# Multi-scale image and text token fusion with linear attention and routed experts

A Trainium2 kernel in raw Bass, and a series of changes to it. Each change is traced through the code, then its result is given.

The kernel tokenises images at three levels, joins the text tokens, runs attention and a dense MLP, and then sends each of 576 tokens to two of 32 experts. The vector engine turns the gate scores into `sched`, which holds a block count and a first block per expert, and into `dest`, the two rows of `ydram` where each token's results will lie. Blocks of 64 slots pass through a pipeline: gpsimd writes `distance`, the vector engine turns it into `onehot`, the tensor engine gathers and multiplies, the scalar engine applies Gelu, the vector engine writes `by`, and the sync engine stores `by` to `ydram`. Counting semaphores order the steps, chiefly `s_dist`, `s_hot_b`, `s_gb`, `s_by` and `s_ys`. After the last store gpsimd gathers rows into `picked_y`, and the vector engine weights them into the output.

## The inputs

The reference program's inputs, by name, type and shape:

~~~text
x: float32 [2, 3, 64, 64]
txt: float32 [2, 32, 192]
L0_tok_W0: float32 [64, 48]
L0_tok_b0: float32 [64]
L0_tok_W1: float32 [64, 192]
L0_tok_b1: float32 [64]
L0_tok_W2: float32 [64, 768]
L0_tok_b2: float32 [64]
L0_tok_Wf: float32 [192, 192]
L0_tok_bf: float32 [192]
L0_tok_idx0: int32 [4096]
L0_tok_idx1: int32 [1024]
L0_tok_idx2: int32 [256]
L0_attn_qkv_w: float32 [192, 576]
L0_attn_qkv_b: float32 [576]
L0_attn_proj_w: float32 [192, 192]
L0_attn_proj_b: float32 [192]
L0_attn_fc1_w: float32 [192, 768]
L0_attn_fc1_b: float32 [768]
L0_attn_fc2_w: float32 [768, 192]
L0_attn_fc2_b: float32 [192]
L0_attn_ln1_w: float32 [192]
L0_attn_ln1_b: float32 [192]
L0_attn_ln2_w: float32 [192]
L0_attn_ln2_b: float32 [192]
L0_ffn_gate_w: float32 [32, 192]
L0_ffn_W1: float32 [32, 192, 512]
L0_ffn_b1: float32 [32, 512]
L0_ffn_W2: float32 [32, 512, 512]
L0_ffn_b2: float32 [32, 512]
L0_ffn_W3: float32 [32, 512, 64]
L0_ffn_b3: float32 [32, 64]
L0_ffn_Wl: float32 [32, 64, 192]
L0_ffn_bl: float32 [32, 192]
~~~

## The kernel

This version passes the check below. Parts that the changes do not touch are left out, as marked.

~~~python
from contextlib import ExitStack
import concourse.bass as bass
from concourse import mybir
ALU = mybir.AluOpType
ACT = mybir.ActivationFunctionType
AX_X = mybir.AxisListType.X
F32 = mybir.dt.float32
BF16 = mybir.dt.bfloat16
I32 = mybir.dt.int32
U32 = mybir.dt.uint32
NBATCH, CH, IMG = 2, 3, 64
TXT = 32
EMB = 64
D = 192
NIMG = IMG * IMG // 16
NTOK = NIMG + TXT
HEAD = 16
HID = 768
E = 32
EHID, BOT = 512, 64
LEVELS = ((1, 5, 6), (2, 3, 24), (4, 1, 96))
TC = 96
NC = NBATCH * NTOK // TC
CPB = NTOK // TC
NT = NBATCH * NTOK
DH = D // 2
SLOTS = 64
MAXJ = NT // SLOTS
MAXB = 2 * NT // SLOTS + E
SHARED = 11520
WBUF = 8
NQ = 42
GROUPS = [(4 * g, min(4, NQ - 4 * g)) for g in range(11)]
PAIRS = [(2 * i, 0 if i < 16 else 1 if i < 20 else 2) for i in range(21)]
def dram_views(a):
    x = a["x"]
    v = {}
    v["x0"] = x.rearrange("b c y (h w) -> (y h) (b c) w", h=2)
    v["x1"] = x.rearrange("b c (p i) (h w) -> h p (b c) i w", i=2, h=4)
    v["x2"] = x.rearrange("b c (p i) (h w) -> h p (b c) i w", i=4, h=8)
    v["i0"] = a["L0_tok_idx0"].rearrange("(t p g) -> p t g", t=2, p=128)
    v["i1"] = a["L0_tok_idx1"].rearrange("(p k) -> p k", k=8)
    v["i2"] = a["L0_tok_idx2"].rearrange("(p k) -> p k", k=2)
    return v
def column(ap):
    return ap.rearrange("(n o) -> n o", o=1)
def row(ap):
    return ap.rearrange("(o n) -> o n", o=1)
def fusion_kernel(nc, a, out):
    ydram = nc.dram_tensor("expert_rows", [MAXB * SLOTS + MAXJ * SLOTS, D], F32, kind="Internal").ap()
    dv = dram_views(a)
    out_chunks = out.rearrange("b (c p) d -> (b c) p d", p=TC)
    with ExitStack() as ctx:
        def sb(name, shape, dt=F32):
            return ctx.enter_context(nc.sbuf_tensor(name, shape, dt))
        def sem(name):
            return ctx.enter_context(nc.semaphore(name))
# ... lines 58 to 60 left out
            def carve(name, shape):
                n = 1
                for k in shape[1:]:
                    n *= k
                at[0] += n
                assert at[0] <= SHARED, name
                v = shared[0:shape[0], at[0] - n:at[0]]
                if len(shape) == 3:
                    return v.rearrange("p (a b) -> p a b", b=shape[2])
                return v.rearrange("p (a b c) -> p a b c", b=shape[2], c=shape[3]) if len(shape) == 4 else v
# ... lines 71 to 73 left out
        bank = [ctx.enter_context(nc.psum_tensor(f"bank{i}", [128, 512], F32)) for i in range(8)]
        ident = sb("ident", [128, 128]); ident_bf = sb("ident_bf", [128, 128], BF16)
        iota_slot = sb("iota_slot", [128, MAXJ * SLOTS + SLOTS])
        iota_lo = iota_slot[:, 0:32]
        neg_part = sb("neg_part", [128, 1])
# ... lines 79 to 127 left out
        ewl = [sb(f"ewl_{s}", [BOT + 1, D]) for s in range(WBUF)]
        zero = sb("zero", [SLOTS, D])
        onehot = routing("onehot", [TC, NC, SLOTS]); distance = routing("distance", [TC, NC, SLOTS])
        bxT = routing("bxT", [DH, 2, SLOTS]); bh1 = routing("bh1", [128, 4, SLOTS]); bh2 = routing("bh2", [128, 4, SLOTS])
        bz = sb("bz", [BOT + 1, SLOTS]); by = routing("by", [SLOTS, D])
        base = an
        picked_y = h1T[0:TC, :, 0:2 * D].rearrange("p c (k d) -> p c k d", k=2)
        s_x = sem("x_loaded"); s_x12 = sem("x12_loaded"); s_idx = sem("idx_loaded")
        s_tw = sem("token_weights_loaded"); s_aw = sem("attn_weights_loaded"); s_txt = sem("text_loaded")
        s_id = sem("identity_built"); s_cst = sem("constants_built"); s_off = sem("hat_offsets_built")
        s_wT = sem("weights_turned"); s_wTc = sem("turned_weights_copied")
        s_hi = sem("hi_ready"); s_bc = sem("hi_spread"); s_hot = sem("hi_onehot_ready"); s_gat = sem("pair_gathered")
        s_pick = sem("pair_picked"); s_xr = sem("x_reordered"); s_hatp = sem("hat_position"); s_hat = sem("hats_built")
        s_fT = sem("features_turned"); s_fTc = sem("features_copied"); s_y = sem("levels_done"); s_yc = sem("levels_copied")
        s_g = sem("level_fused"); s_gc = sem("level_fused_copied"); s_h = sem("h_summed"); s_hc = sem("h_ready")
        s_st = sem("stats_ready"); s_r = sem("rstd_ready"); s_n = sem("normed"); s_nT = sem("normed_turned")
        s_xT = sem("xT_ready"); s_q = sem("q_done"); s_qe = sem("q_exp"); s_qc = sem("q_ready")
        s_kv = sem("kv_done"); s_ke = sem("k_exp"); s_vc = sem("v_ready"); s_kc = sem("k_ready")
        s_kvs = sem("kv_summed"); s_kvc = sem("kv_ready"); s_o = sem("attn_out"); s_oc = sem("attn_out_ready")
        s_pr = sem("proj_done"); s_x2 = sem("x2_ready"); s_base = sem("base_ready")
        s_f1 = sem("fc1_done"); s_f1c = sem("fc1_ready"); s_f2 = sem("fc2_done"); s_h3 = sem("h3_ready")
        s_lg = sem("logits_done"); s_mx = sem("logits_shifted"); s_ex = sem("exp_done"); s_sel = sem("selected")
        s_rk = sem("ranks_done"); s_sched = sem("schedule_ready"); s_bzo = sem("ones_row_set")
        s_dist = sem("block_distance_ready"); s_hot_b = sem("block_onehot_ready"); s_gb = sem("block_gathered"); s_bx = sem("block_x_ready")
        s_w1 = [sem(f"block_w1_done_{g}") for g in range(2)]; s_h1 = sem("block_h1_ready"); s_w2 = [sem(f"block_w2_done_{g}") for g in range(2)]
        s_h2 = sem("block_h2_ready"); s_w3 = sem("block_w3_done"); s_z = sem("block_z_ready")
        s_wl = sem("block_wl_done"); s_by = sem("block_y_ready"); s_ys = sem("block_y_stored")
        s_ed = sem("expert_done"); s_ew = [sem(f"expert_weights_{s}") for s in range(WBUF)]
        s_pk = sem("rows_picked"); s_o1 = sem("weighted"); s_fin = sem("out_ready"); s_zero = sem("zeros_ready"); s_fill = sem("rows_filled"); s_out = sem("out_stored")
        s_dc = sem("vector_chain"); s_pc = sem("pool_chain"); s_ac = sem("scalar_chain"); s_ones = sem("ones_rows")
        block = ctx.enter_context(nc.Block())
        def trips(eng, e):
            n = eng.value_load(sched[0:1, 0, bass.ds(e, 1)], min_val=1, max_val=MAXJ)
            first = eng.value_load(sched[0:1, 1, bass.ds(e, 1)], min_val=0, max_val=MAXB)
            return n, first
        def chained(eng, s):
            count = [0]
            def link(ins):
                count[0] += 1
                ins.then_inc(s, 1)
                eng.wait_ge(s, count[0])
            return link
        def load_expert(sp, e, s):
            def at(name):
                return a[name][bass.ds(e, 1)]
            sp.dma_start(ew1[s][:, :, :], at("L0_ffn_W1").rearrange("o (k p) h -> p (o k) h", p=DH)).then_inc(s_ew[s], 16)
            sp.dma_start(ew2[s][:, :, :], at("L0_ffn_W2").rearrange("o (k p) h -> p (o k) h", p=128)).then_inc(s_ew[s], 16)
            sp.dma_start(ew3[s][:, :, :], at("L0_ffn_W3").rearrange("o (k p) h -> p (o k) h", p=128)).then_inc(s_ew[s], 16)
            sp.dma_start(ewl[s][0:BOT, :], at("L0_ffn_Wl").rearrange("o p h -> (o p) h")).then_inc(s_ew[s], 16)
            sp.dma_start(ewl[s][BOT:BOT + 1, :], at("L0_ffn_bl")).then_inc(s_ew[s], 16)
        @block.sync
        def _(sp):
            sp.dma_start(idx[:, 0:32].rearrange("p (t g) -> p t g", t=2), dv["i0"]).then_inc(s_idx, 16)
            sp.dma_start(idx[:, 32:40], dv["i1"]).then_inc(s_idx, 16)
            sp.dma_start(idx[:, 40:42], dv["i2"]).then_inc(s_idx, 16)
            sp.dma_start(x0[:, :, :], dv["x0"]).then_inc(s_x, 16)
            for i in range(4):
                for bc in range(6):
                    sp.dma_start(x1[i:128:4, bc, :, :], dv["x1"][i, :, bc]).then_inc(s_x12, 16)
            for i in range(8):
                for bc in range(6):
                    sp.dma_start(x2[i:128:8, bc, :, :], dv["x2"][i, :, bc]).then_inc(s_x12, 16)
            for s in range(WBUF):
                load_expert(sp, s, s)
            sp.wait_ge(s_zero, 1)
            sp.dma_start(ydram[E * SLOTS:, :].rearrange("(k p) d -> p k d", p=SLOTS),
                         zero[:, :].unsqueeze(1).to_broadcast([SLOTS, MAXB + MAXJ - E, D])).then_inc(s_fill, 16)
            sp.wait_ge(s_fill, 16)
            sp.wait_ge(s_sched, 1)
            def store_rows(n, first):
                with sp.Fori(0, n) as j:
                    b = sp.snap(first + j)
                    sp.wait_ge(s_by, b + 1)
                    sp.nop(nofuse=True)
                    sp.dma_start(ydram[bass.ds(b * SLOTS, SLOTS), :], by[:, :]).then_inc(s_ys, 16)
            with sp.Fori(0, E // WBUF - 1) as i:
                for s in range(WBUF):
                    e = sp.snap(i * WBUF + s)
                    n, first = trips(sp, e)
                    store_rows(n, first)
                    sp.wait_ge(s_ed, e + 1)
                    sp.nop(nofuse=True)
                    load_expert(sp, e + WBUF, s)
            with sp.Fori(E - WBUF, E) as e:
                n, first = trips(sp, e)
                store_rows(n, first)
            for c in range(NC):
                sp.wait_ge(s_fin, c + 1)
                sp.dma_start(out_chunks[c], an[:, c, :]).then_inc(s_out, 16)
            sp.wait_ge(s_out, 16 * NC)
        @block.gpsimd
        def _(pool):
            link = chained(pool, s_pc)
            link(pool.memset(ident[:, :], 0.0))
            link(pool.affine_select(out=ident[:, :], in_=ident[:, :], compare_op=ALU.not_equal, fill=1.0, base=0,
                                    pattern=[[-1, 128]], channel_multiplier=1))
            pool.tensor_copy(ident_bf[:, :], ident[:, :]).then_inc(s_id, 1)
            pool.iota(neg_part[:, :], [[0, 1]], base=0, channel_multiplier=-1,
                      allow_small_or_imprecise_dtypes=True).then_inc(s_id, 1)
            pool.iota(iota_slot[:, :], [[1, MAXJ * SLOTS + SLOTS]], base=0, channel_multiplier=0,
                      allow_small_or_imprecise_dtypes=True).then_inc(s_id, 1)
            pool.iota(hat_t[:, :, :], [[0, NBATCH], [1, NIMG]], base=0, channel_multiplier=0,
# ... lines 230 to 251 left out
            for i in range(3):
                pool.dma_start(tb[:, i:i + 1], column(a[f"L0_tok_b{i}"])).then_inc(s_tw, 16)
            pool.dma_start(bf_bc[:, :], row(a["L0_tok_bf"]).to_broadcast([TC, D])).then_inc(s_tw, 16)
            for b in range(NBATCH):
                pool.dma_start(h[TC - TXT:TC, CPB * b + CPB - 1, :], a["txt"][b]).then_inc(s_txt, 16)
# ... lines 257 to 265 left out
            for k in range(6):
                pool.dma_start(fc1_b[:, k:k + 1], column(a["L0_attn_fc1_b"][k * 128:(k + 1) * 128])).then_inc(s_aw, 16)
            pool.dma_start(fc2_bc[:, :], row(a["L0_attn_fc2_b"]).to_broadcast([TC, D])).then_inc(s_aw, 16)
            pool.wait_ge(s_st, 1)
            link(pool.tensor_scalar(var_e[:, :], mv[:, :, 1], 1e-5, None, ALU.add))
            link(pool.tensor_tensor(r1[:, :], var_e[:, :], minus_half[0:TC, :], ALU.pow))
            link(pool.tensor_tensor(rt[:, :], r1[:, :], r1[:, :], ALU.mult))
            link(pool.tensor_tensor(rt[:, :], rt[:, :], mv[:, :, 1], ALU.mult))
            link(pool.tensor_scalar(rt[:, :], rt[:, :], 1e-8, None, ALU.add))
            link(pool.tensor_tensor(r2[:, :], rt[:, :], minus_half[0:TC, :], ALU.pow))
            pool.tensor_tensor(r12[:, :], r1[:, :], r2[:, :], ALU.mult).then_inc(s_r, 1)
            pool.wait_ge(s_r, 1)
            for t in (oT, xT):
                link(pool.memset(t[DH:DH + 1, 1, :], 1.0))
            link(pool.memset(bz[BOT:BOT + 1, :], 1.0))
            pool.memset(vt[:, :, :, DH:DH + 1], 1.0).then_inc(s_ones, 1)
            pool.wait_ge(s_st, 2)
            link(pool.tensor_scalar(var_e[:, :], mv[:, :, 1], 1e-8, None, ALU.add))
            pool.tensor_tensor(r1[:, :], var_e[:, :], minus_half[0:TC, :], ALU.pow).then_inc(s_r, 1)
            pool.wait_ge(s_aw, 16 * 21)
            for c in range(NC):
                link(pool.tensor_tensor(base[:, c, :], h[:, c, :], x2t[:, c, :], ALU.add))
                pool.tensor_tensor(base[:, c, :], base[:, c, :], fc2_bc[:, :], ALU.add).then_inc(s_base, 1)
            pool.wait_ge(s_st, 3)
            link(pool.tensor_scalar(var_e[:, :], mv[:, :, 1], 1e-5, None, ALU.add))
            pool.tensor_tensor(r1[:, :], var_e[:, :], minus_half[0:TC, :], ALU.pow).then_inc(s_r, 1)
            pool.wait_ge(s_sched, 1)
            def slot_distance(e, j, b):
                pool.wait_ge(s_hot_b, b)
                pool.nop(nofuse=True)
                pool.tensor_tensor(distance[:, :, :],
                                   iota_slot[0:TC, bass.ds(j * SLOTS, SLOTS)].unsqueeze(1).to_broadcast([TC, NC, SLOTS]),
                                   slot_of[:, :, bass.ds(e, 1)].to_broadcast([TC, NC, SLOTS]),
                                   ALU.subtract).then_inc(s_dist, 1)
            with pool.Fori(0, E) as e:
                n, first = trips(pool, e)
                with pool.Fori(0, n) as j:
                    slot_distance(e, j, pool.snap(first + j))
            n, first = trips(pool, E - 1)
            last = pool.snap(first + n)
            slot_distance(E - 1, 0, last)
            slot_distance(E - 1, 0, pool.snap(last + 1))
            pool.wait_ge(s_ys, last * 16)
            pool.nop(nofuse=True)
            for c in range(NC):
                for k in range(2):
                    pool.indirect_dma_start(out=picked_y[:, c, k, :], out_offset=None, in_=ydram[:, :],
                                            in_offset=bass.IndirectOffsetOnAxis(ap=dest[:, c, k:k + 1], axis=0)
                                            ).then_inc(s_pk, 16)
        @block.vector
        def _(dve):
            link = chained(dve, s_dc)
            dve.memset(zero[:, :], 0.0).then_inc(s_zero, 1)
            dve.wait_ge(s_idx, 48)
            for (at, n), bits in zip(((0, 32), (32, 8), (40, 2)), (5, 3, 1)):
                dve.tensor_scalar(hi_i[:, at:at + n], idx[:, at:at + n], bits, None, ALU.logical_shift_right)
                last = dve.tensor_scalar(lo_i[:, at:at + n], idx[:, at:at + n], (1 << bits) - 1, None, ALU.bitwise_and)
            link(last)
            dve.tensor_copy(hi_bf[:, :], hi_i[:, :]).then_inc(s_hi, 1)
            link(dve.tensor_copy(lo_f[:, :], lo_i[:, :]))
            dve.wait_ge(s_id, 3)
            for l, (at, n) in enumerate(((0, 32), (32, 8), (40, 2))):
                w = 1 << LEVELS[l][1]
                last = dve.tensor_tensor(lo_mask[l][:, :, :], iota_lo[:, 0:w].unsqueeze(1).to_broadcast([128, n, w]),
                                         lo_f[:, at:at + n].unsqueeze(2).to_broadcast([128, n, w]), ALU.is_equal)
            link(last)
            dve.wait_ge(s_off, 3)
            for l, (t, n) in enumerate(((hat1, 64), (hat2, 16))):
                p = t.shape[0]
                link(dve.tensor_scalar(t[:, :, :], hat_t[0:p, :, :], n / NIMG, 0.5 * n / NIMG - 0.5, ALU.mult, ALU.add))
                dve.tensor_scalar(t[:, :, :], t[:, :, :], 0.0, float(n - 1), ALU.max, ALU.min).then_inc(s_hatp, 1)
            for i, (q, l) in enumerate(PAIRS):
# ... lines 338 to 341 left out
                link(dve.tensor_tensor(tmp, bank[6 + i % 2][:, 0:384].rearrange("p (k f w) -> p k f w", k=2, w=w),
                                       lo_mask[l][:, q0:q0 + 2, :].unsqueeze(2).to_broadcast([128, 2, f, w]), ALU.mult))
                dst = feat[l][:, :, :].rearrange("p b (k f) -> p k b f", f=f // 2)[:, q0:q0 + 2]
                src = picked[:, i % 2, :].rearrange("p (k b f w) -> p k b f w", k=2, b=2, w=w)
# ... lines 346 to 361 left out
            dve.wait_ge(s_hc, NC)
            dve.nop(nofuse=True).then_inc(s_st, 1)
            def normalise(dst, src, scale, c):
                return dve.tensor_scalar(dst[:, c, :], src[:, c, :], mv[:, c, 0:1], scale[:, c:c + 1],
                                         ALU.subtract, ALU.mult)
            def turned(first, k_lnw):
                for k in range(2):
                    for b in range(NBATCH):
                        i = 2 * k + b
                        dve.wait_ge(s_nT, first + i + 1)
                        dst = xT[0:DH, k, b * NTOK:(b + 1) * NTOK]
                        if k_lnw is None:
                            ins = dve.tensor_copy(dst, bank[i][0:DH, 0:NTOK])
                        else:
                            ins = dve.tensor_scalar(dst, bank[i][0:DH, 0:NTOK], lnw[:, k_lnw, k:k + 1],
                                                    lnw[:, k_lnw + 1, k:k + 1], ALU.mult, ALU.add)
                        ins.then_inc(s_xT, 1)
# ... lines 379 to 381 left out
            for c in range(NC):
                last = normalise(an, h, r1, c)
            link(last)
            dve.wait_ge(s_aw, 16 * 21)
            turned(0, 0)
# ... lines 387 to 399 left out
            kvp = bank[2][0:DH, 0:4 * (DH + 1)].rearrange("p (g n) -> p g n", g=4)
            dve.tensor_tensor(kv[:, :, :], kvp[:, :, 0:DH], heads[:, :].unsqueeze(1).to_broadcast([DH, 4, DH]), ALU.mult).then_inc(s_kvc, 1)
            link(dve.tensor_copy(ksum[:, :], kvp[:, :, DH]))
            dve.tensor_tensor(ks[:, :, :], heads[:, :].unsqueeze(1).to_broadcast([DH, 4, DH]),
                              ksum[:, :].unsqueeze(2).to_broadcast([DH, 4, DH]), ALU.mult).then_inc(s_kvc, 1)
            for i in range(4):
                b, m = i // 2, i % 2
# ... lines 407 to 410 left out
            for c in range(NC):
# ... lines 412 to 416 left out
                link(dve.bn_aggr(mv[:, c, :], stats[:, c, :]))
            dve.nop(nofuse=True).then_inc(s_st, 1)
            dve.wait_ge(s_r, 2)
            for c in range(NC):
                normalise(norm, x2t, r1, c).then_inc(s_n, 1)
            turned(4, 2)
            for c in range(NC):
# ... lines 424 to 429 left out
                link(dve.bn_aggr(mv[:, c, :], stats[:, c, :]))
            dve.nop(nofuse=True).then_inc(s_st, 1)
            dve.wait_ge(s_r, 3)
            for c in range(NC):
# ... lines 434 to 437 left out
            link(dve.tensor_reduce(sm[:, :], lg, AX_X, ALU.max))
            dve.tensor_tensor(sc[:, :, :], lg, sm[:, :].unsqueeze(2).to_broadcast([TC, NC, E]), ALU.subtract).then_inc(s_mx, 1)
            dve.wait_ge(s_ex, 1)
            link(dve.tensor_reduce(sm[:, :], sc[:, :, :], AX_X, ALU.add))
            link(dve.reciprocal(sm[:, :], sm[:, :]))
            link(dve.tensor_tensor(sc[:, :, :], sc[:, :, :], sm[:, :].unsqueeze(2).to_broadcast([TC, NC, E]), ALU.mult))
            for c in range(NC):
                last = dve.max(top[:, c, :], sc[:, c, :])
            link(last)
            for c in range(NC):
                last = dve.max_index(topi[:, c, :], top[:, c, :], sc[:, c, :])
            link(last)
            link(dve.tensor_copy(topf[:, :, :], topi[:, :, 0:2]))
            for k in range(2):
                last = dve.tensor_tensor(oneh[:, k, :, :], iota_slot[0:TC, 0:E].unsqueeze(1).to_broadcast([TC, NC, E]),
                                         topf[:, :, k:k + 1].to_broadcast([TC, NC, E]), ALU.is_equal)
            link(last)
            ins = dve.tensor_tensor(sel[:, :, :], oneh[:, 0, :, :], oneh[:, 1, :, :], ALU.add)
            ins.then_inc(s_sel, 1)
            link(dve.tensor_tensor(tws[:, :], top[:, :, 0], top[:, :, 1], ALU.add))
            link(dve.tensor_scalar(tws[:, :], tws[:, :], 1e-20, None, ALU.add))
            link(dve.reciprocal(tws[:, :], tws[:, :]))
            link(dve.tensor_tensor(tw[:, :, :], top[:, :, 0:2], tws[:, :].unsqueeze(2).to_broadcast([TC, NC, 2]), ALU.mult))
            dve.wait_ge(s_rk, 1)
            link(dve.tensor_copy(cnt[:, :, :], bank[5][0:TC, 0:NC * E].rearrange("p (c e) -> p c e", c=NC)))
# ... lines 463 to 465 left out
            link(dve.tensor_tensor(rank[:, :, :], bank[5][0:TC, NC * E:2 * NC * E].rearrange("p (c e) -> p c e", c=NC),
                                   pre[:, 0:NC, :], ALU.add))
            link(dve.tensor_scalar(blk_f[:, :], pre[:, NC, :], float(SLOTS - 1), float(SLOTS), ALU.add, ALU.max))
            link(dve.tensor_copy(blk_i[:, 0, :], blk_f[:, :]))
            link(dve.tensor_scalar(blk_i[:, 1, :], blk_i[:, 0, :], SLOTS.bit_length() - 1, None, ALU.logical_shift_right))
            link(dve.tensor_copy(blk_f[:, :], blk_i[:, 1, :]))
            link(dve.tensor_copy(cum[:, 0, :], blk_f[:, :]))
            at, step = 0, 1
            while step < E:
                dve.tensor_copy(cum[:, 1 - at, 0:step], cum[:, at, 0:step])
                link(dve.tensor_tensor(cum[:, 1 - at, step:E], cum[:, at, step:E], cum[:, at, 0:E - step], ALU.add))
                at, step = 1 - at, 2 * step
            link(dve.tensor_tensor(cum[:, 1 - at, :], cum[:, at, :], blk_f[:, :], ALU.subtract))
            first_blk = cum[:, 1 - at, :]
            link(dve.tensor_scalar(placed[:, :, :], rank[:, :, :], 1.0, None, ALU.add))
            link(dve.tensor_tensor(placed[:, :, :], placed[:, :, :], sel[:, :, :], ALU.mult))
            link(dve.tensor_scalar(slot_of[:, :, :], placed[:, :, :], -1.0, None, ALU.add))
            dve.tensor_copy(sched[:, 0, :], blk_f[0:1, :])
            link(dve.tensor_copy(sched[:, 1, :], first_blk[0:1, :]))
            dve.nop(nofuse=True).then_inc(s_sched, 1)
            link(dve.scalar_tensor_tensor(out=place[:, :, :], in0=first_blk.unsqueeze(1).to_broadcast([TC, NC, E]),
                                          scalar=float(SLOTS), in1=rank[:, :, :], op0=ALU.mult, op1=ALU.add))
            for k in range(2):
                link(dve.tensor_tensor(placed[:, :, :], place[:, :, :], oneh[:, k, :, :], ALU.mult))
                link(dve.tensor_reduce(dest_f[:, :, k], placed[:, :, :], AX_X, ALU.add))
            link(dve.tensor_copy(dest[:, :, :], dest_f[:, :, :]))
            def copy_x(b1):
                dve.wait_ge(s_gb, b1)
                dve.nop(nofuse=True)
                dve.tensor_copy(bxT[:, :, :], bank[4][0:DH, 0:2 * SLOTS].rearrange("p (k s) -> p k s", k=2)).then_inc(s_bx, 1)
            def slots_onehot(b1):
                dve.wait_ge(s_dist, b1)
                dve.nop(nofuse=True)
                dve.tensor_scalar(onehot[:, :, :], distance[:, :, :], 0.0, None, ALU.is_equal).then_inc(s_hot_b, 1)
            slots_onehot(1)
            copy_x(1)
            slots_onehot(2)
            with dve.Fori(0, E) as e:
                n, first = trips(dve, e)
                with dve.Fori(0, n) as j:
                    b = dve.snap(first + j)
                    copy_x(b + 2)
                    slots_onehot(b + 3)
                    dve.wait_ge(s_w3, b + 1)
                    dve.nop(nofuse=True)
                    dve.tensor_scalar(bz[0:BOT, :], bank[5][0:BOT, 0:SLOTS], b3T[:, bass.ds(e, 1)], None, ALU.add).then_inc(s_z, 1)
                    dve.wait_ge(s_wl, b + 1)
                    dve.nop(nofuse=True)
                    dve.wait_ge(s_ys, b * 16)
                    dve.nop(nofuse=True)
                    dve.tensor_copy(by[:, :], bank[6][0:SLOTS, 0:D]).then_inc(s_by, 1)
            dve.wait_ge(s_pk, 16 * 2 * NC)
            for c in range(NC):
                link(dve.scalar_tensor_tensor(out=norm[:, c, :], in0=picked_y[:, c, 0, :], scalar=tw[:, c, 0:1],
                                              in1=h3[:, c, :], op0=ALU.mult, op1=ALU.add))
                dve.scalar_tensor_tensor(out=an[:, c, :], in0=picked_y[:, c, 1, :], scalar=tw[:, c, 1:2],
                                         in1=norm[:, c, :], op0=ALU.mult, op1=ALU.add).then_inc(s_fin, 1)
        @block.scalar
        def _(act):
            link = chained(act, s_ac)
            act.wait_ge(s_x12, 16 * 72)
            for b in range(NBATCH):
                for iy in range(2):
                    o = b * 12 + iy * 6
                    act.copy(x1r[:, o:o + 6, :].rearrange("p (x c) l -> p c x l", c=3),
                             x1[:, 3 * b:3 * b + 3, iy, :].rearrange("p c (l x) -> p c x l", x=2)).then_inc(s_xr, 1)
                for iy in range(4):
                    o = b * 48 + iy * 12
                    act.copy(x2r[:, o:o + 12, :].rearrange("p (x c) l -> p c x l", c=3),
                             x2[:, 3 * b:3 * b + 3, iy, :].rearrange("p c (l x) -> p c x l", x=4)).then_inc(s_xr, 1)
            act.wait_ge(s_id, 3)
            for g, (q, n) in enumerate(GROUPS):
                act.wait_ge(s_bc, g + 1)
                if g >= 2:
                    act.wait_ge(s_gat, 2 * (g - 1))
                link(act.activation(hot_t[:, g % 2, 0:n * 128], bank[4 + g % 2][:, 0:n * 128], ACT.Abs, bias=neg_part[:, 0:1]))
                act.activation(hot[:, g % 2, 0:n * 128], hot_t[:, g % 2, 0:n * 128], ACT.Relu, scale=-1.0, bias=1.0).then_inc(s_hot, 1)
# ... lines 543 to 589 left out
            def gelu_1(b1, e):
                for g in range(2):
                    act.wait_ge(s_w1[g], b1)
                    act.nop(nofuse=True)
                    for c in (2 * g, 2 * g + 1):
                        act.activation(bh1[:, c, :], bank[g][:, (c % 2) * SLOTS:(c % 2 + 1) * SLOTS], ACT.Gelu,
                                       bias=b1T[:, c, bass.ds(e, 1)]).then_inc(s_h1, 1)
            def gelu_2(b1, e):
                for g in range(2):
                    act.wait_ge(s_w2[g], b1)
                    act.nop(nofuse=True)
                    for c in (2 * g, 2 * g + 1):
                        act.activation(bh2[:, c, :], bank[2 + g][:, (c % 2) * SLOTS:(c % 2 + 1) * SLOTS], ACT.Gelu,
                                       bias=b2T[:, c, bass.ds(e, 1)]).then_inc(s_h2, 1)
            gelu_1(1, 0)
# ... lines 605 to 623 left out
        def _(pe):
            pe.wait_ge(s_hi, 1)
            pe.wait_ge(s_id, 3)
            def spread(g):
                q, n = GROUPS[g]
                if g >= 2:
                    pe.wait_ge(s_hot, g - 1)
                for k in range(n):
                    ins = pe.matmul(bank[4 + g % 2][:, k * 128:(k + 1) * 128], hi_bf[:, q + k:q + k + 1].to_broadcast([128, 128]),
                                    ident_bf[:, :], start=True, stop=True)
                ins.then_inc(s_bc, 1)
# ... lines 635 to 716 left out
            def turn_normed(first):
                pe.wait_ge(s_n, first + NC)
                for k in range(2):
                    for b in range(NBATCH):
                        for t in range(CPB):
                            ins = pe.transpose(bank[2 * k + b][0:DH, t * TC:(t + 1) * TC],
                                               norm[:, b * CPB + t, k * DH:(k + 1) * DH], ident[0:TC, 0:TC])
                        ins.then_inc(s_nT, 1)
# ... lines 725 to 773 left out
                f, b = i // 2, i % 2
                if i >= 4:
                    pe.wait_ge(s_f1c, i - 3)
                for k in range(2):
                    ins = pe.matmul(bank[4 + i % 4][:, 0:NTOK], fc1_w[:, k, f * 128:(f + 1) * 128],
                                    xT[0:DH, k, b * NTOK:(b + 1) * NTOK], start=(k == 0), stop=(k == 1))
                ins.then_inc(s_f1, 1)
            pe.wait_ge(s_f1c, 12)
            for c in range(NC):
                if c >= 2:
                    pe.wait_ge(s_h3, c - 1)
                for f in range(6):
                    ins = pe.matmul(bank[c % 2][0:TC, 0:D], h1T[:, f, c * TC:(c + 1) * TC], fc2_w[:, f, :],
                                    start=(f == 0), stop=(f == 5))
                ins.then_inc(s_f2, 1)
            turn_normed(2 * NC)
            pe.wait_ge(s_xT, 12)
            for c in range(NC):
                for k in range(2):
                    ins = pe.matmul(bank[4][0:TC, c * E:(c + 1) * E], xT[0:DH, k, c * TC:(c + 1) * TC], gateT[:, k, :],
                                    start=(k == 0), stop=(k == 1))
            ins.then_inc(s_lg, 1)
            pe.wait_ge(s_sel, 1)
            flat = sel[:, :, :].rearrange("p c e -> p (c e)")
            pe.matmul(bank[5][0:TC, 0:NC * E], ones[0:TC, 0:TC], flat, start=True, stop=True)
            pe.matmul(bank[5][0:TC, NC * E:2 * NC * E], earlier[:, :], flat, start=True, stop=True).then_inc(s_rk, 1)
            pe.wait_ge(s_sched, 1)
            def gather_block(b1):
                pe.wait_ge(s_hot_b, b1)
                pe.nop(nofuse=True)
                for k in range(2):
                    for c in range(NC):
                        ins = pe.matmul(bank[4][0:DH, k * SLOTS:(k + 1) * SLOTS], norm[:, c, k * DH:(k + 1) * DH],
                                        onehot[:, c, :], start=(c == 0), stop=(c == NC - 1))
                ins.then_inc(s_gb, 1)
            def w1_block(b1, s):
                pe.wait_ge(s_bx, b1)
                pe.nop(nofuse=True)
                for c in range(4):
                    for k in range(2):
                        ins = pe.matmul(bank[c // 2][:, (c % 2) * SLOTS:(c % 2 + 1) * SLOTS],
                                        ew1[s][:, k, c * 128:(c + 1) * 128], bxT[:, k, :], start=(k == 0), stop=(k == 1))
                    if c % 2:
                        ins.then_inc(s_w1[c // 2], 1)
            def w2_block(b1, s):
                pe.wait_ge(s_h1, b1 * 4)
                pe.nop(nofuse=True)
                for c in range(4):
                    for k in range(4):
                        ins = pe.matmul(bank[2 + c // 2][:, (c % 2) * SLOTS:(c % 2 + 1) * SLOTS],
                                        ew2[s][:, k, c * 128:(c + 1) * 128], bh1[:, k, :], start=(k == 0), stop=(k == 3))
                    if c % 2:
                        ins.then_inc(s_w2[c // 2], 1)
            def w3_block(b1, s):
                pe.wait_ge(s_h2, b1 * 4)
                pe.nop(nofuse=True)
                for k in range(4):
                    ins = pe.matmul(bank[5][0:BOT, 0:SLOTS], ew3[s][:, k, :], bh2[:, k, :], start=(k == 0), stop=(k == 3))
                ins.then_inc(s_w3, 1)
            def wl_block(b1, s):
                pe.wait_ge(s_z, b1)
                pe.nop(nofuse=True)
                return pe.matmul(bank[6][0:SLOTS, 0:D], bz[:, :], ewl[s][:, :], start=True, stop=True)
            def step(b1, s, s_next):
                w2_block(b1, s)
                w1_block(b1 + 1, s_next)
                w3_block(b1, s)
                gather_block(b1 + 2)
                wl_block(b1, s).then_inc(s_wl, 1)
            def same_expert(n, first, s):
                with pe.If(n > 1):
                    with pe.Fori(1, n) as j:
                        b1 = pe.snap(first + j)
                        step(b1, s, s)
            def expert(e, s, loads_next):
                n, first = trips(pe, e)
                same_expert(n, first, s)
                b1 = pe.snap(first + n)
                pe.wait_ge(s_ew[(s + 1) % WBUF], loads_next)
                pe.nop(nofuse=True)
                step(b1, s, (s + 1) % WBUF)
                pe.nop(nofuse=True).then_inc(s_ed, 1)
            gather_block(1)
            pe.wait_ge(s_ew[0], 80)
# ... lines 858 to 870 left out
_INS = (["x", "txt"] + [f"L0_tok_{n}" for n in ("W0", "b0", "W1", "b1", "W2", "b2", "Wf", "bf", "idx0", "idx1", "idx2")]
# ... lines 872 to 874 left out
def kernel(**inputs):
# ... lines 876 to 881 left out
    for name in _INS:
        a = _np.ascontiguousarray(inputs[name])
        arrays[f"in_{name}_dram"] = a
        args[name] = nc.dram_tensor(f"in_{name}_dram", a.shape, _mybir.dt.from_np(a.dtype), kind="ExternalInput").ap()
    out = nc.dram_tensor("out_0_dram", (NBATCH, NTOK, D), F32, kind="ExternalOutput").ap()
# ... lines 887 to 890 left out
~~~

## The check

Each version is built for the chip and then run in the instruction-level simulator with its race detector on. The run must end, and the outputs must be finite and agree with the reference within bounds. A version can fail by a data race (a PSUM bank conflict among them), a semaphore race, a deadlock, NaN or inf, wrong values, a read of memory that it has not written, or a refusal by the build. The simulator fills memory that was never written with NaN and refuses most reads of bytes that still belong to an earlier tile.

## Change 1, to the kernel above

~~~diff
--- before.py
+++ after.py
@@ -189,10 +189,6 @@
                     sp.dma_start(x2[i:128:8, bc, :, :], dv["x2"][i, :, bc]).then_inc(s_x12, 16)
             for s in range(WBUF):
                 load_expert(sp, s, s)
-            sp.wait_ge(s_zero, 1)
-            sp.dma_start(ydram[E * SLOTS:, :].rearrange("(k p) d -> p k d", p=SLOTS),
-                         zero[:, :].unsqueeze(1).to_broadcast([SLOTS, MAXB + MAXJ - E, D])).then_inc(s_fill, 16)
-            sp.wait_ge(s_fill, 16)
             sp.wait_ge(s_sched, 1)
             def store_rows(n, first):
                 with sp.Fori(0, n) as j:
~~~

The change removes the `sync` engine's wait on `s_zero`, the DMA that writes `zero` into the rows of `ydram` from `E * SLOTS` on, and the wait on `s_fill`. Two things are to be checked: whether every row of `ydram` that the gathers into `picked_y` read has been written by `store_rows`, and whether no remaining wait depends on the removed DMA or on `s_fill`.

The gathers index `ydram` with `dest`. For a token's chosen expert that is `first_blk` times 64 plus `rank`, where `rank` adds the `earlier` product of `sel` to `pre[:, 0:NC, :]`, the token's position within its expert. `blk_f` takes `pre[:, NC, :]`, adds 63, takes at least 64 and shifts right by 6, so each expert's blocks cover all its positions. The same two values fill `sched`, and `store_rows(n, first)` writes blocks `first` to `first + n - 1`. The sync loops cover experts 0 to 23 in three trips of eight, then 24 to 31. Every indexed row is therefore stored. `pool.wait_ge(s_ys, last * 16)` asks for 16 from each of `last` stores, so all have landed before a gather starts.

`s_fill` was raised by the removed DMA and awaited by the removed wait. The waits that guard `by` and `ydram`, `b * 16` and `last * 16`, count `s_ys`, which the stores alone raise. The memset of `zero` still raises `s_zero` and waits for nothing. The sync engine goes straight to `sp.wait_ge(s_sched, 1)`, which still precedes its reads of `sched`.

Verdict: it passes the check.

Result: the version passed the check.

## Change 2, to the kernel above

~~~diff
--- before.py
+++ after.py
@@ -305,7 +305,7 @@
             last = pool.snap(first + n)
             slot_distance(E - 1, 0, last)
             slot_distance(E - 1, 0, pool.snap(last + 1))
-            pool.wait_ge(s_ys, last * 16)
+            pool.wait_ge(s_ys, last * 16 + 16)
             pool.nop(nofuse=True)
             for c in range(NC):
                 for k in range(2):
~~~

The change raises the `gpsimd` engine's wait on `s_ys` ahead of the gathers into `picked_y` from `last * 16` to `last * 16 + 16`. Two things are to be checked: whether the DMAs that increment `s_ys` bring it to `last * 16 + 16`, and whether every store of `by` into `ydram` has landed when the first gather is issued.

`s_ys` is raised by the DMA in `store_rows`, 16 per block. The sync loops run it for experts 0 to 23 in three trips of `WBUF` = 8 and then for experts 24 to 31, with `n` blocks each. Since `first` is the running sum of earlier counts, `last = first + n` of expert 31 is the number of all blocks. The stores therefore add `16 * last` in total. The zero fill of `ydram` is one more DMA, but it carries `.then_inc(s_fill, 16)`. The count on `s_ys` ends at `last * 16`, which is 16 below the new threshold.

At `last * 16` every store has already landed, so the stricter wait adds no ordering; it is simply never met.

Gpsimd stays before the first `indirect_dma_start`, so none of the twelve gathers is issued and `s_pk` stays at 0. The vector engine finishes its block loop and stops at `dve.wait_ge(s_pk, 16 * 2 * NC)`, so `s_fin` is never raised. The sync engine has finished its stores and stops at `sp.wait_ge(s_fin, c + 1)` with `c` = 0. No engine left can add to `s_ys`.

Verdict: it deadlocks.

Result: the version deadlocked.

~~~text
DeadlockException: Deadlock detected!
simulate(): machine quiescent with 17 timeline(s) still parked — deadlock:
  core 0 I-1080: parked on SemWait { wait: SyncWait { sync_type: semaphore, id: 171, ant_name: Some("block_y_stored"), wait_mode: sem_ge_reg, wait_value: None, wait_reg: Some("Pool_tmp_1077") }, receive_overhead_ns: 8 }
  core 0 I-1664: parked on SemWait { wait: SyncWait { sync_type: semaphore, id: 181, ant_name: Some("rows_picked"), wait_mode: sem_ge_imm, wait_value: Some(192), wait_reg: None }, receive_overhead_ns: 7 }
  core 0 I-1666: parked on DeviceAcquire { device: Engine { engine: DVE, component: WAIT_STAGE }, role: OTHER, parts: DeviceParts { mask: 65535, mode: 0 } }
  core 0 I-1667: parked on DeviceAcquire { device: Engine { engine: DVE, component: WAIT_STAGE }, role: OTHER, parts: DeviceParts { mask: 65535, mode: 0 } }
[cut]
~~~

## Change 3, to the kernel above

~~~diff
--- before.py
+++ after.py
@@ -291,7 +291,7 @@
             pool.tensor_tensor(r1[:, :], var_e[:, :], minus_half[0:TC, :], ALU.pow).then_inc(s_r, 1)
             pool.wait_ge(s_sched, 1)
             def slot_distance(e, j, b):
-                pool.wait_ge(s_hot_b, b)
+                pool.wait_ge(s_hot_b, b + 1)
                 pool.nop(nofuse=True)
                 pool.tensor_tensor(distance[:, :, :],
                                    iota_slot[0:TC, bass.ds(j * SLOTS, SLOTS)].unsqueeze(1).to_broadcast([TC, NC, SLOTS]),
@@ -497,6 +497,7 @@
                 dve.wait_ge(s_dist, b1)
                 dve.nop(nofuse=True)
                 dve.tensor_scalar(onehot[:, :, :], distance[:, :, :], 0.0, None, ALU.is_equal).then_inc(s_hot_b, 1)
+            dve.nop(nofuse=True).then_inc(s_hot_b, 1)
             slots_onehot(1)
             copy_x(1)
             slots_onehot(2)
@@ -799,7 +800,7 @@
             pe.matmul(bank[5][0:TC, NC * E:2 * NC * E], earlier[:, :], flat, start=True, stop=True).then_inc(s_rk, 1)
             pe.wait_ge(s_sched, 1)
             def gather_block(b1):
-                pe.wait_ge(s_hot_b, b1)
+                pe.wait_ge(s_hot_b, b1 + 1)
                 pe.nop(nofuse=True)
                 for k in range(2):
                     for c in range(NC):
~~~

The change adds a `nop` on the vector engine that increments `s_hot_b` once ahead of `slots_onehot(1)`, and raises by one the waits on `s_hot_b` in `slot_distance` and `gather_block`. Two things are to be checked: whether the added increment can arrive without waiting on the first `slot_distance`, and whether each raised wait still stands for the same completed `slots_onehot` call.

The added `dve.nop(nofuse=True).then_inc(s_hot_b, 1)` stands after the vector work that builds `sched` and `dest` and before `slots_onehot(1)`, whose wait on `s_dist` is the vector engine's first on `slot_distance`. The `nop` thus brings `s_hot_b` to 1 with no help from `slot_distance`. The Trainium skill's page "PSUM — Partial Sum Buffer" says that an increment on a `nop` does not show that earlier engine work is complete; here it stands for no data. The first `slot_distance` has `b` = 0, waits for 1 and proceeds, raising `s_dist` to 1, on which `slots_onehot(1)` waits.

The `nop` is therefore always the first unit of the count. `slot_distance` number `b` waits for `b + 1`: the `nop` and `b` calls of `slots_onehot`, the last of which read the contents about to be overwritten. `gather_block(b1)` waits for `b1 + 1`: the `nop` and `b1` calls, so its `onehot` is written. The totals suffice: two calls ahead of the loop and `last` inside it, plus the `nop`, make `last + 3`; the highest wait of `gather_block`, that of `gather_block(last + 1)`, is `last + 2`, and gpsimd's highest is `last + 2` too.

Verdict: it passes the check.

Result: the version passed the check.
